# A change to a kernel

A Trainium2 kernel in raw Bass. Each change is traced through the code before it is run; then its result is given, and at the end why.

## The inputs

From the reference program:

~~~python
kernel_name = 'mk_xattn_seq_d2_seqx_r4_ddf4c1'
~~~

The reference program's inputs, by name, type and shape:

~~~text
x: float32 [4, 512, 256]
ctx_768: float32 [4, 1601, 192]
L0_xattn_Wq1: float32 [256, 1024]
L0_xattn_Wk1: float32 [256, 1024]
L0_xattn_Wv1: float32 [256, 1024]
L0_xattn_Wo1: float32 [1024, 256]
L0_xattn_bo1: float32 [256]
L0_xattn_Wq2: float32 [256, 1024]
L0_xattn_Wk2: float32 [192, 1024]
L0_xattn_Wv2: float32 [192, 1024]
L0_xattn_Wo2: float32 [1024, 256]
L0_xattn_bo2: float32 [256]
L0_xattn_Wp: float32 [256, 2048]
L0_xattn_bp: float32 [2048]
L0_xattn_Wf: float32 [1024, 256]
L0_xattn_bf: float32 [256]
L0_xattn_g1: float32 [256]
L0_xattn_b1: float32 [256]
L0_xattn_g2: float32 [256]
L0_xattn_b2: float32 [256]
L0_xattn_g3: float32 [256]
L0_xattn_b3: float32 [256]
L1_xattn_sq_w: float32 [256, 256]
L1_xattn_sk_w: float32 [256, 256]
L1_xattn_sv_w: float32 [256, 256]
L1_xattn_so_w: float32 [256, 256]
L1_xattn_so_b: float32 [256]
L1_xattn_cq_w: float32 [256, 256]
L1_xattn_ck_w: float32 [192, 256]
L1_xattn_cv_w: float32 [192, 256]
L1_xattn_co_w: float32 [256, 256]
L1_xattn_co_b: float32 [256]
L1_xattn_n1_g: float32 [256]
L1_xattn_n1_b: float32 [256]
L1_xattn_n2_g: float32 [256]
L1_xattn_n2_b: float32 [256]
L1_xattn_n3_g: float32 [256]
L1_xattn_n3_b: float32 [256]
L1_xattn_n4_g: float32 [256]
L1_xattn_n4_b: float32 [256]
L1_xattn_f1_w1: float32 [256, 1024]
L1_xattn_f1_b1: float32 [1024]
L1_xattn_f1_w2: float32 [1024, 256]
L1_xattn_f1_b2: float32 [256]
L1_xattn_f2_w1: float32 [256, 1024]
L1_xattn_f2_b1: float32 [1024]
L1_xattn_f2_w2: float32 [1024, 256]
L1_xattn_f2_b2: float32 [256]
~~~

## The kernel

This version passes the check below. Parts that the changes do not touch are left out, as marked.

~~~python
import math
from contextlib import ExitStack, suppress
from typing import Callable, NamedTuple
import concourse.bass as bass
from concourse import mybir
F32 = mybir.dt.float32
F32R = mybir.dt.float32r
ALU = mybir.AluOpType
ACT = mybir.ActivationFunctionType
AX = mybir.AxisListType
P = 128
B = 4
NQ = 512
DIM = 256
KT = DIM // P
CTX = 192
CROWS = 2 * P
CREST = CTX - P
SC = 1601
SCP = SC + 1
HEADS = 16
FF = 1024
FT = FF // P
W1_ = "L1_xattn_"
SBUF_ROOM = 205 * 1024
EPS = 1e-5
BANK = 512
class Attention:
    def __init__(self, name, layer, keys, cross):
        self.name, self.layer, self.keys, self.cross = name, layer, keys, cross
# ... lines 31 to 34 left out
        self.groups_b = HEADS // self.G
        self.NG = B * self.groups_b
# ... lines 37 to 40 left out
        self.scale = self.dh ** -0.5
# ... lines 42 to 44 left out
        self.rows = self.inner // self.groups_b
# ... lines 46 to 48 left out
        return [c for c in (2 * cp, 2 * cp + 1) if c < self.NC]
SELF0 = Attention("self0", 0, NQ, False)
# ... lines 51 to 61 stand in the diff
           ("L1_xattn_n1_g", 2), ("L1_xattn_n1_b", 2), ("L1_xattn_n2_g", 2), ("L1_xattn_n2_b", 2),
# ... lines 63 to 69 left out
def words(ap):
    return ap.bitcast(F32) if ap.dtype == F32R else ap
class Program:
    def __init__(self, nc, ins, out, keep):
        self.nc, self.ins, self.out, self.keep = nc, ins, out, keep
        self.phase_sems, self.old_sems, self.handles, self.old_handles = ExitStack(), ExitStack(), [], []
        self.done_sems, self.done_handles = ExitStack(), []
        def dram(name, shape, dt):
            return nc.dram_tensor(name, shape, dt, kind="Internal").ap()
# ... lines 79 to 93 left out
    def sbuf(self, name, shape, dt):
        return self.keep.enter_context(self.nc.sbuf_tensor(name, shape, dt))
    def sem(self, name):
        handle = self.phase_sems.enter_context(self.nc.semaphore(name))
        self.handles.append(handle)
        return handle
# ... lines 100 to 112 left out
    def clear(self, pool, handles):
        numbers = sorted(handle.num for handle in handles)
        first = 0
        for n in range(1, len(numbers) + 1):
            if n == len(numbers) or numbers[n] != numbers[n - 1] + 1:
                pool.sem_clear(range(numbers[first], numbers[n - 1] + 1))
                first = n
# ... lines 120 to 122 left out
def setup_phase(pr):
# ... lines 124 to 126 left out
    with ExitStack() as st:
        block = st.enter_context(nc.Block())
# ... lines 129 to 144 left out
def wide_projection(pr, name, attn, x_in, after=None, x_out=None, fill=False):
# ... lines 146 to 148 left out
    cross = a.cross
    ko = after[0].groups_b if after else 0
# ... lines 151 to 154 left out
    LAST = B - 1
    NX = 1 if after else 2
# ... lines 157 to 159 left out
    OP = 2
# ... lines 161 to 163 left out
    kvs = sorted(ks + vs, key=lambda step: (step[1] + 0.5) / len(ks if step[0] == "k" else vs))
# ... lines 165 to 167 left out
    def of(b, steps):
        return [(kind, m, b) for kind, m in steps] if 0 <= b < B else []
    front = [("after", 0), ("after", 1), ("residual", 0)]
    mean, var_, scale, shift = ([(kind, 0)] for kind in ("mean", "var", "scale", "shift"))
    context = [("context", 0), ("context", 1)]
    def sem(what):
        return pr.sem(f"{name}_{what}")
    w_raw = [sem(f"w_raw{s}") for s in range(8)]
    w_hi, w_split = sem("w_hi"), sem("w_split")
    x_loaded, x_stored, x_summed = ([sem(f"{what}{n}") for n in range(NX)] for what in
                                    ("x_loaded", "x_stored", "x_summed"))
    o_first, o_loaded = [sem(f"o_first{n}") for n in range(ko // OP)], sem("o_loaded")
    ctx_loaded, ctx_hi_done, ctx_split = sem("ctx_loaded"), sem("ctx_hi_done"), sem("ctx_split")
    d_tile, d_read, a_tile, a_read = sem("d_tile"), sem("d_read"), sem("a_tile"), sem("a_read")
# ... lines 182 to 188 left out
    with ExitStack() as st:
        def sb(what, shape, dt=F32):
            return st.enter_context(nc.sbuf_tensor(f"{name}_{what}", shape, dt))
        weights = []
        def weight(which, p, t, n):
            pair = [sb(f"{which}_{h}", [p, t, n], F32R) for h in ("hi", "lo")]
# ... lines 195 to 200 left out
        if after:
            wo = weight(after[1], P, ko, DIM)
            wq = weight(attn[3], P, KT, a.inner)
        x = [sb(f"x{n}", [P, KT, NQ]) for n in range(NX)]
        xc, sq = sb("xc", [P, KT, NQ]), sb("sq", [P, KT, NQ])
        ud = sq
        var = sb("var", [P, NQ])
        with nc.sbuf_tensor(f"{name}_k_raw", [P, 2, 1024], F32) as k_raw:
            pass
        sp_hi, sp_lo = sb("split_hi", [P, SPL, NQ], F32R), sb("split_lo", [P, SPL, NQ], F32R)
        with nc.sbuf_tensor(f"{name}_qv_raw", [P, 2 * NZ, 1024], F32) as qv_raw:
            pass
        z = [[sb(f"z{n}_{h}", [P, KT, NQ], F32R) for h in ("hi", "lo")] for n in range(NZ)]
        v_sb = sb("v_sb", [P, VPL, a.inner])
        if after:
            x_from = sb("x_from", [P, KT, NQ])
            o = [sb(f"o_{h}", [P, ko, NQ], F32R) for h in ("hi", "lo")]
        if cross:
            ctx_raw = sb("ctx_raw", [P, 2, SCP])
            c = [sb(f"c_{h}", [P, 2, SCP], F32R) for h in ("hi", "lo")]
# ... lines 221 to 226 left out
        pieces, split_by = [], {}
        for which, hi, lo, p, t, n in weights:
# ... lines 229 to 235 left out
        def split(first, last):
            return [("piece", i, 0) for i in range(split_by[first] if first else 0, split_by[last])]
        if after:
            parts = [[("load_o", n)] for n in range(ko // OP)]
            first = ks[:6] + [s for s in kvs if s not in ks[:6]]
# ... lines 241 to 272 left out
        block = st.enter_context(nc.Block())
        def product3(out, w, wsl, y, ysl, kts):
            n = 0
            for kt in range(kts):
                for wi, yi in ((0, 0), (0, 1), (1, 0)):
                    last = nc.tensor.matmul(out, w[wi][(slice(None), kt) + wsl], y[yi][(slice(None), kt) + ysl],
                                            start=(n == 0), stop=(n == 3 * kts - 1))
                    n += 1
            return last
# ... lines 282 to 291 left out
            def load_x(b):
                dst = x_from if after else x[b % NX]
                sp.dma_start(dst[:], x_in[b]).then_inc(x_loaded[b % NX], 16)
            def load_o(b):
                for h in range(2):
                    sp.dma_start(words(o[h][:]), pr.o[after[0].name][h][b * ko:(b + 1) * ko]
                                 .rearrange("g p n -> p g n")).then_inc(o_loaded, 16)
            def load_context(b):
                sp.dma_start(ctx_raw[:], pr.ins["ctx"][b]).then_inc(ctx_loaded, 16)
            def load_pieces(first, last):
                for _, i, _ in split(first, last):
                    sp.dma_start(pieces[i][3], pieces[i][0]).then_inc(w_raw[i], 16)
# ... lines 304 to 375 left out
        def _(pe):
            def free_d(step):
                if d_no[step] >= ND:
                    pe.wait_ge(d_read, d_no[step] - ND + 1)
                return d_bank(step)
# ... lines 381 to 384 left out
            for step in steps:
                kind, m, b = step
                if kind == "after" and b == 0:
                    if m:
                        continue
                    outs = [free_d(("after", t, b)) for t in range(KT)]
# ... lines 391 to 492 left out
        def _(dve):
            for step in steps:
# ... lines 495 to 498 left out
                if kind == "piece":
                    dve.wait_ge(w_hi, m + 1)
                    hi, lo, raw, stacked = pieces[m][1:]
# ... lines 502 to 511 left out
                        dve.wait_ge(d_tile, d_no["after", t, b] + 1)
                        nc.vector.scalar_tensor_tensor(out=xb[:, t, :], in0=d_bank(("after", t, b)),
                                                       scalar=pr.vcol(after[2], t), in1=x_from[:, t, :],
                                                       op0=ALU.add, op1=ALU.add).then_inc(x_summed[0], 1)
# ... lines 516 to 549 left out
                elif kind == "context":
                    dve.wait_ge(ctx_hi_done, KT * b + m + 1)
                    nc.vector.tensor_tensor(c[1][:, m], ctx_raw[:, m], c[0][:, m].bitcast(F32), ALU.subtract)\
                        .then_inc(ctx_split, 1)
                elif kind in ("q", "k"):
                    n, w = split_no[step], NQ if kind == "q" else k_place(m)[2]
                    dve.wait_ge(hi_done, n + 1)
# ... lines 557 to 571 stand in the diff
    slots = 3 if a.cross else 4
    shapes = {"k_stack": [P, 2, a.kp], "q_stack": [P, 2, NQ], "v": [P, a.NC, P]}
    return [n % slots for n in range(a.NG - slots, a.NG)], shapes
def narrow_regions(a):
    order, shapes = narrow_slots(a)
    slot = sum(tile_bytes(shape) for shape in shapes.values())
    dead = (len(order) - 1) * slot
    late = dead + slot + tile_bytes([P, 4, 4, BANK])
# ... lines 580 to 583 left out
def feed_phase(pr, name, after, ff, attn=None, x_in=None, x_out=None, before=None):
# ... lines 585 to 588 left out
    cross = a is not None and a.cross
    ko = after[0].groups_b
# ... lines 591 to 594 left out
    LAST = B - 1
# ... lines 596 to 601 left out
    def front(b):
        return [("after", 0, b), ("after", 1, b), ("residual", 0, b)] if b < B else []
    def norm(ln, b, part):
        return [(part, ln, b)] if 0 <= b < B else []
    def of(b, steps):
        return [(kind, m, b) for kind, m in steps] if 0 <= b < B else []
    def gates(b, m0, m1):
        return of(b, [("gate", m) for m in range(m0, m1)])
    kvs = sorted(ks + vs, key=lambda step: (step[1] + 0.5) / len(ks if step[0] == "k" else vs))
    outs = [("gate_end", 0), ("out", 0), ("out", 1), ("store_x", 0)]
# ... lines 612 to 624 left out
    def window_cross(b):
        held, now = (b, B) if b == LAST else (B, b if b else B)
        return (gates(b + 1, 0, 1) + norm(1, b, "mean") + of(b if b else B, [("context", 0)]) + gates(b + 1, 1, 2)
# ... lines 628 to 632 left out
                + of(b + 1, outs[1:2]) + norm(0, b + 2, "shift") + of(b + 1, outs[2:]))
    def takes_d(kind):
        return kind in ("after", "mean", "var", "q", "k", "out") or (kind == "gate" and geglu)
    def takes_a(kind):
        return kind in ("gate", "v")
    ND, NA = 4, 4
# ... lines 639 to 652 stand in the diff
    x_summed, centred = sem("x_summed"), sem("centred")
    squared, inverted, rooted, scaled = sem("squared"), sem("inverted"), sem("rooted"), sem("scaled")
    z_hi_done, z_done = sem("z_hi_done"), sem("z_done")
    u_hi, u_lo, hi_done = sem("u_hi"), sem("u_lo"), sem("hi_done")
# ... lines 657 to 659 left out
    with ExitStack() as st:
        room_at, room_ends = narrow_regions(before) if before else ({}, {})
        region_of = {what: region for region, tiles in FEED_PLACES.get(name, {}).items() for what in tiles}
        def put(what, shape, dt, at):
            with ExitStack() as below:
                if at:
                    below.enter_context(nc.sbuf_tensor(f"{name}_below_{what}", [P, at // 4], F32))
                return below.enter_context(nc.sbuf_tensor(f"{name}_{what}", shape, dt))
        def sb(what, shape, dt=F32):
            if not before:
                return st.enter_context(nc.sbuf_tensor(f"{name}_{what}", shape, dt))
            region = region_of.get(what, "top")
            at = room_at[region]
            room_at[region] += tile_bytes(shape)
            assert room_at[region] <= room_ends[region], (name, what, region)
            starts[what] = at
            return put(what, shape, dt, at)
# ... lines 677 to 679 left out
            pair = [sb(f"{which}_{h}", [p, t, n], F32R) for h in ("hi", "lo")]
            weights.append((which, pair[0], pair[1], p, t, n))
            return pair
        wo = weight(after[1], P, ko, DIM)
# ... lines 684 to 687 left out
        w2 = weight(ff[5], P, FT, DIM)
        if attn:
            wq = weight(attn[3], P, KT, a.inner)
            if not cross:
                wk = weight(attn[4], P, KT, a.inner)
                wv = weight(attn[5], P, KT, a.inner)
        x = [sb(f"x{n}", [P, KT, NQ]) for n in range(2)]
        x_from = sb("x_from", [P, KT, NQ])
        xc, sq = sb("xc", [P, KT, NQ]), sb("sq", [P, KT, NQ])
        ud = sq
# ... lines 698 to 710 stand in the diff
            sp_hi, sp_lo = sb("split_hi", [P, SPL, NQ], F32R), sb("split_lo", [P, SPL, NQ], F32R)
            v_sb = sb("v_sb", [P, VPL, a.groups_b * P])
            if cross:
                if not before:
                    with nc.sbuf_tensor(f"{name}_ctx_raw", [P, 2, SCP], F32) as ctx_raw:
                        pass
                c = [sb(f"c_{h}", [P, 2, SCP], F32R) for h in ("lo", "hi")][::-1]
                if before:
                    ctx_raw = put("ctx_raw", [P, 2, SCP], F32, starts["c_lo"])
# ... lines 720 to 724 left out
        pieces, split_by = [], {}
        for which, hi, lo, p, t, n in weights:
# ... lines 727 to 729 left out
            for t0 in range(0, t, step):
                for n0 in range(0, n, 1024):
                    t1, n1 = min(t, t0 + step), min(n, n0 + 1024)
                    stacked = for_context and t0 == 1
# ... lines 734 to 750 stand in the diff
            for b in range(B):
                steps += window_cross(b)
        elif attn:
            steps += norm(0, 0, "mean") + split(w_o, w_1) + norm(0, 0, "var") + split(w_1, w_last)
            steps += norm(0, 0, "scale") + norm(0, 0, "shift") + gates(0, 0, 4) + front(1) + gates(0, 4, 5)
            steps += norm(0, 1, "mean") + gates(0, 5, 7) + norm(0, 1, "var") + gates(0, 7, FT) + of(0, outs[:1])
            steps += norm(0, 1, "scale") + of(0, outs[1:2]) + norm(0, 1, "shift") + of(0, outs[2:])
# ... lines 758 to 766 stand in the diff
        d_no = {step: n for n, step in enumerate(s for s in steps if takes_d(s[0]))}
        a_no = {step: n for n, step in enumerate(s for s in steps if takes_a(s[0]))}
        split_no = {step: n for n, step in enumerate(s for s in steps if s[0] in "qk")}
        v_no = {step: n for n, step in enumerate(s for s in steps if s[0] == "v")}
        ln_no = {step[1:]: n for n, step in enumerate(s for s in steps if s[0] == "mean")}
# ... lines 772 to 776 left out
            return ps[:, ND + a_no[step] % NA, :]
# ... lines 778 to 797 stand in the diff
        def rest_of_piece(dve, m):
            dve.wait_ge(w_hi, m + 1)
            hi, lo, stacked = pieces[m][1], pieces[m][2], pieces[m][6]
            if stacked:
                nc.vector.tensor_tensor(hi[CREST:P], raw_piece(m)[CREST:P], hi[CREST:P].bitcast(F32),
# ... lines 803 to 812 stand in the diff
            for kt in range(kts):
                for wi, yi in ((0, 0), (0, 1), (1, 0)):
                    last = nc.tensor.matmul(out, w[wi][(slice(None), kt) + wsl], y[yi][(slice(None), kt) + ysl],
                                            start=(n == 0), stop=(n == 3 * kts - 1))
                    n += 1
            return last
        def product5(out, x_, xsl, y, ysl):
            pairs = [(x_[0][:, 0], y[0][:, 0]), (x_[0][:, 0], y[1][:, 0]), (x_[1][:, 0], y[0][:, 0]),
                     (x_[0][:, 1], y[0][:, 1])]
            rest = (x_[0], y[1]) if x_ is not c else (x_[1], y[0])
            pairs.append(tuple(t[:, 1] for t in rest))
            for n, (p_, r_) in enumerate(pairs):
                last = nc.tensor.matmul(out, p_[:, xsl], r_[:, ysl], start=(n == 0), stop=(n == 4))
            return last
        @block.sync
# ... lines 828 to 837 stand in the diff
                n, b = split_no[step], step[2]
                sp.wait_ge(d_read, d_no[step] + 1)
                for part, src in zip(scr, (sp_hi, sp_lo)):
                    flat = part.rearrange("(b g) r s -> b (g r) s", b=B)
                    sp.dma_start(flat[b, m * P:(m + 1) * P, c0:c0 + w], words(src[:, n % SPL, 0:w]))\
                        .then_inc(split_stored[n % SPL], 16)
            def load_pieces(first, last):
                for _, i, _ in split(first, last):
                    if i >= NR:
# ... lines 847 to 863 stand in the diff
                elif kind == "load_context":
                    sp.wait_ge(d_tile, ctx_last[b - 1] + 1)
                    sp.wait_ge(a_tile, v_last[b - 1] + 1)
                    load_context(b)
                elif kind == "store_x":
                    for t in ([slice(0, KT)] if b < LAST else [slice(t, t + 1) for t in range(KT)]):
                        sp.wait_ge(d_read, d_no["out", t.stop - 1, b] + 1)
                        sp.dma_start(x_out[b][:, t], x[b % 2][:, t]).then_inc(x_stored, 16)
# ... lines 872 to 886 left out
        @block.gpsimd
        def _(pool):
            if not before:
                pr.clear_old(pool)
            if attn:
                pad = v_sb[:].rearrange("p s (h m) -> p (s h) m", m=32)
                nc.gpsimd.memset(pad[:, :, 16:32], 0.0).then_inc(pad_done, 1)
                pool.wait_ge(pad_done, 1)
                nc.gpsimd.memset(pad[:, :, 16:17], 1.0).then_inc(pad_done, 1)
            if before:
                pool.wait_ge(x_stored, 16)
                pr.clear(pool, pr.done_handles)
        @block.tensor
        def _(pe):
            def free_d(step):
                if d_no[step] >= ND:
                    pe.wait_ge(d_read, d_no[step] - ND + 1)
                return d_bank(step)
            def free_a(step):
                if a_no[step] >= NA:
                    pe.wait_ge(a_read, a_no[step] - NA + 1)
                elif end and a_no[step] == NA - 1:
                    pe.wait_ge(*end.out_copied)
# ... lines 910 to 914 left out
            for step in steps:
                kind, m, b = step
                if kind == "after" and b == 0:
                    if m:
                        continue
                    pe.wait_ge(w_split, split_by[w_o])
                    if end:
                        pe.wait_ge(*end.maxima_read)
                    for kt in range(ko):
                        if kt % OP == 0:
                            pe.wait_ge(o_first[kt // OP], 32)
# ... lines 926 to 939 stand in the diff
                    else:
                        pe.wait_ge(x_summed, KT * (b + 1))
                    statistic(free_d(step), x[b % 2])
                elif kind == "var":
                    pe.wait_ge(squared, 2 * ln_no[m, b] + 2)
                    statistic(free_d(step), sq)
                elif kind == "gate":
                    if m == 0:
                        pe.wait_ge(w_split, split_by[w_1])
# ... lines 949 to 991 left out
        def _(act):
            def u_round(b, m):
                if m == 0 and b == 0:
                    act.wait_ge(w_split, len(pieces))
                if geglu:
                    act.wait_ge(d_read, d_no["gate", m, b] + 1)
                else:
                    act.wait_ge(a_read, a_no["gate", m, b] + 1)
                nc.scalar.copy(u[0][:, m, :], uf[:, gate_no(b, m) % GR, :]).then_inc(u_hi, 1)
# ... lines 1001 to 1010 stand in the diff
                        act.wait_ge(centred, 2 * ln_no[m, b] + n + 1)
                        nc.scalar.activation(sq[:, :, half], xc[:, :, half], ACT.Square).then_inc(squared, 1)
                elif kind == "scale":
                    for n, half in enumerate(HALVES):
                        act.wait_ge(inverted, 2 * ln_no[m, b] + n + 1)
                        nc.scalar.activation(var[:, half], var[:, half], ACT.Sqrt).then_inc(rooted, 1)
                elif kind == "shift":
                    if m == 0 and b:
                        act.wait_ge(a_tile, a_no["gate", FT - 1, b - 1] + 1)
                        if geglu:
                            act.wait_ge(d_tile, d_no["gate", FT - 1, b - 1] + 1)
# ... lines 1022 to 1032 left out
                elif kind == "gate":
                    g = gate_no(b, m)
                    act.wait_ge(a_tile, a_no[step] + 1)
                    if g >= GR and geglu:
                        act.wait_ge(d_read, d_no["gate", (g - GR) % FT, (g - GR) // FT] + 1)
                    elif g >= GR:
                        act.wait_ge(u_lo, g - GR + 1)
                    nc.scalar.activation(gate[:, g % GR, :], a_bank(step), ACT.Gelu,
                                         bias=pr.vcol(ff[4], FT * geglu + m)).then_inc(a_read, 1)
                    if m:
                        u_round(b, m - 1)
# ... lines 1044 to 1051 stand in the diff
                    if n >= SPL:
                        act.wait_ge(split_stored[n % SPL], 32 * (n // SPL))
                    nc.scalar.copy(sp_hi[:, n % SPL, 0:w], d_bank(step)[:, 0:w]).then_inc(hi_done, 1)
# ... lines 1055 to 1064 left out
        def _(dve):
            def u_low(b, m):
                dve.wait_ge(u_hi, gate_no(b, m) + 1)
                nc.vector.tensor_tensor(u[1][:, m, :], uf[:, gate_no(b, m) % GR, :], u[0][:, m, :].bitcast(F32),
                                        ALU.subtract).then_inc(u_lo, 1)
            for step in steps:
                kind, m, b = step
                xb = x[b % 2]
# ... lines 1073 to 1082 stand in the diff
                    if b >= 2:
                        dve.wait_ge(x_stored, 16 * (b - 1))
                    for t in range(KT):
                        dve.wait_ge(d_tile, d_no["after", t, b] + 1)
                        nc.vector.scalar_tensor_tensor(out=xb[:, t, :], in0=d_bank(("after", t, b)),
                                                       scalar=pr.vcol(after[2], t), in1=x_from[:, t, :],
# ... lines 1089 to 1091 left out
                elif kind == "mean":
                    mean = d_bank(step)
# ... lines 1094 to 1121 left out
                elif kind == "gate":
                    g = gate_no(b, m)
                    if geglu:
                        dve.wait_ge(a_read, a_no[step] + 1)
                        if g >= GR:
                            dve.wait_ge(u_lo, g - GR + 1)
                        nc.vector.scalar_tensor_tensor(
                            out=uf[:, g % GR, :], in0=d_bank(step), scalar=pr.vcol(ff[4], m), in1=gate[:, g % GR, :],
                            op0=ALU.add, op1=ALU.mult).then_inc(d_read, 1)
                    if m:
                        u_low(b, m - 1)
# ... lines 1133 to 1141 stand in the diff
                elif kind in ("q", "k"):
                    n, w = split_no[step], NQ if kind == "q" else k_place(m)[2]
                    dve.wait_ge(hi_done, n + 1)
                    nc.vector.tensor_tensor(sp_lo[:, n % SPL, 0:w], d_bank(step)[:, 0:w],
                                            sp_hi[:, n % SPL, 0:w].bitcast(F32), ALU.subtract).then_inc(d_read, 1)
def attend_narrow(pr, name, a, block, ahead):
    nc = pr.nc
    pr.join_phase()
    NC, KP, S, NB, NG = a.NC, a.kp, a.keys, a.NB, a.NG
    SLOTS = 3 if a.cross else 4
    RC = 4
    PAIRS = 2 * 4 * NB
    NI = 2 * PAIRS
# ... lines 1155 to 1157 left out
    OS = 3
    T = NG * NC
    HALF = NQ // 2
    LAST = a.chunk_rows(NC - 1)
# ... lines 1162 to 1181 left out
    def sem(what):
        return pr.sem(f"{name}_{what}")
    loaded = [sem(f"loaded{s}") for s in range(SLOTS)]
# ... lines 1185 to 1187 left out
    item_done, item_read, max_done, turned = sem("item_done"), sem("item_read"), sem("max_done"), sem("turned")
    max_stored, row_loaded = ([sem(f"{what}{n}") for n in range(2)] for what in ("max_stored", "row_loaded"))
    st_done, exp_done, pv_done, pv_copied = sem("st_done"), sem("exp_done"), sem("pv_done"), sem("pv_copied")
    den_loaded, inv_loaded = ([sem(f"{what}{s}") for s in range(OS)] for what in ("den_loaded", "inv_loaded"))
    inverted, inv_stored, divided = sem("inverted"), sem("inv_stored"), sem("divided")
    sums_turned, inv_turned = sem("sums_turned"), sem("inv_turned")
# ... lines 1194 to 1199 stand in the diff
        kst, qst, v = {}, {}, {}
# ... lines 1201 to 1207 left out
        o_hi, o_lo = sb("o_hi", [P, OS, NQ], F32R), sb("o_lo", [P, OS, NQ], F32R)
# ... lines 1209 to 1221 left out
        def _(sp):
# ... lines 1223 to 1274 left out
            def store(n):
# ... lines 1276 to 1279 left out
                for dst, src in zip(pr.o[a.name], (o_hi, o_lo)):
                    sp.dma_start(dst[n], words(src[:, n % OS, :])).then_inc(o_stored[n % OS], 16)
            def at(step, n):
                if 0 <= n < NG:
                    step(n)
# ... lines 1285 to 1290 stand in the diff
                store_maxima(1)
            def groups_done(n):
                sp.wait_ge(st_done, n * E)
                sp.wait_ge(pv_done, 2 * n * NC)
# ... lines 1295 to 1307 stand in the diff
                    at(load_v, i + SLOTS - 1)
                    at(store_inverses, i - 1)
# ... lines 1310 to 1319 stand in the diff
                else:
                    at(load_maxima, i + 1)
                    at(load_kq, i + SLOTS - 1)
# ... lines 1323 to 1330 stand in the diff
            nc.gpsimd.memset(row_max[:], 0.0).then_inc(pad_set, 1)
            def divide(i):
                pool.wait_ge(pv_copied, i + 1)
# ... lines 1334 to 1410 left out
        def _(act):
# ... lines 1412 to 1415 left out
            def raw_copy(i):
# ... lines 1417 to 1419 left out
                nc.scalar.copy(o_full[:, i % OS, :], pv[:]).then_inc(pv_copied, 1)
            def high_part(i):
# ... lines 1422 to 1425 left out
                if i >= OS:
# ... lines 1427 to 1432 stand in the diff
                    raw_copy(i - 1)
# ... lines 1434 to 1438 left out
                for m in range(4):
                    e = 4 * tau + m
# ... lines 1441 to 1447 stand in the diff
        @block.vector
        def _(dve):
            def turn(i):
                dve.wait_ge(item_read, (i + 1) * NI)
# ... lines 1452 to 1486 left out
            for tau in range(T):
# ... lines 1488 to 1492 left out
                if not a.cross and tau >= INVERT_AT and (tau - INVERT_AT) % NC == 0:
# ... lines 1494 to 1500 stand in the diff
            dve.wait_ge(inv_turned, 1 if a.cross else NG)
            nc.vector.tensor_tensor(o_full[:, last, :], o_full[:, last, :], inv[:, last, :], ALU.mult)\
                .then_inc(last_divided, 1)
            dve.wait_ge(o_hi_done, NG)
# ... lines 1505 to 1512 stand in the diff
    end = attend_narrow(pr, names[0], a, block, ahead)
    with suppress(StopIteration):
        stage.send(end)
def attend_wide(pr, name, a):
    nc = pr.nc
    pr.start_phase()
    NC, NCP, KP, S, NB, NG = a.NC, a.NCP, a.kp, a.keys, a.NB, a.NG
    SLOTS = 3 if a.cross else 5
    RC = 3 if a.cross else 4
    OS = 3 if a.cross else 4
    PAIRS = 4 * NB
    NI = 2 * PAIRS
# ... lines 1525 to 1528 left out
    LAST = a.chunk_rows(NC - 1)
# ... lines 1530 to 1555 left out
    def sem(what):
        return pr.sem(f"{name}_{what}")
    loaded = [sem(f"loaded{s}") for s in range(SLOTS)]
# ... lines 1559 to 1561 left out
    item_done, item_read, max_done, turned = sem("item_done"), sem("item_read"), sem("max_done"), sem("turned")
    max_stored, row_loaded = ([sem(f"{what}{n}") for n in range(2)] for what in ("max_stored", "row_loaded"))
    st_done, exp_done, pv_done, pv_copied = sem("st_done"), sem("exp_done"), sem("pv_done"), sem("pv_copied")
# ... lines 1565 to 1567 left out
    o_stored = [sem(f"o_stored{s}") for s in range(OS)]
    with ExitStack() as st:
        def sb(what, shape, dt=F32):
            return st.enter_context(nc.sbuf_tensor(f"{name}_{what}", shape, dt))
# ... lines 1572 to 1584 left out
        o_hi, o_lo = sb("o_hi", [P, OS, NQ], F32R), sb("o_lo", [P, OS, NQ], F32R)
# ... lines 1586 to 1588 left out
        block = st.enter_context(nc.Block())
# ... lines 1590 to 1892 left out
        pr = Program(nc, ins, out, keep)
# ... lines 1894 to 1901 left out
        for _ in feed_phase(pr, "p2", x_in=pr.x, x_out=pr.x, after=(CROSS0, w0 + "Wo2", w0 + "bo2"),
                      ff=("geglu", w0 + "g3", w0 + "b3", w0 + "Wp", w0 + "bp", w0 + "Wf", w0 + "bf"),
                      attn=(SELF1, w1 + "n1_g", w1 + "n1_b", w1 + "sq_w", w1 + "sk_w", w1 + "sv_w")):
# ... lines 1905 to 1923 left out
    ctx = _np.zeros((B, SCP, CROWS), arr["ctx_768"].dtype)
# ... lines 1925 to 1938 left out
    ins = {n: nc.dram_tensor(n + "_in", t.shape, _mybir.dt.from_np(t.dtype), kind="ExternalInput").ap()
           for n, t in arrays.items()}
# ... lines 1941 to 1945 left out
~~~

## The check

Each version is built for the chip and then run in the instruction-level simulator with its race detector on. The run must end, and the outputs must be finite and agree with the reference within bounds. A version can fail by a data race, a semaphore race, a deadlock, NaN or inf, wrong values, a read of memory that it has not written, or a refusal by the build. The simulator fills memory that was never written with NaN and refuses most reads of bytes that still belong to an earlier tile. The race detector takes semaphore waits and drains, with what follows from them, as order. Queue order serves between TensorE's matmuls and transposes, except in the row-tile case below; on another engine it does not order a compute instruction's write after an earlier compute instruction's read, whatever the distance. It also counts as data races, when nothing orders them, two engines on one PSUM bank and 32-partition quadrant, reads included; two matmuls from different row tiles of one tiling mode into one bank and quadrant; and two Pool instructions in which different Q7 cores both read or both write the same 16 partitions, the cores being counted from each operand's start partition. A wait on an engine's compute instruction covers its earlier compute instructions. Most reads of SBUF or PSUM bytes last written under another tensor's name are refused, padding included.

## Change 1, to the kernel above

~~~diff
--- before.py
+++ after.py
@@ -51,11 +51,11 @@
 CROSS0 = Attention("cross0", 0, SC, True)
 SELF1 = Attention("self1", 1, NQ, False)
 CROSS1 = Attention("cross1", 1, SC, True)
-FEED_PLACES = {"p3": {"dead": ("o_hi", "o_lo", "c_lo"),
+FEED_PLACES = {"p3": {"dead": ("o0_hi", "o0_lo", "x_from", "xc", "sq"),
                       "late": (W1_ + "f1_w1_hi", W1_ + "f1_w1_lo", W1_ + "f1_w2_hi", W1_ + "f1_w2_lo", "x0", "x1", "var"),
                       "tail": ("u_lo", "gate", W1_ + "cq_w_hi", W1_ + "cq_w_lo")},
-               "p4": {"dead": ("u_hi", "x_from", "o_hi", "o_lo", W1_ + "co_w_hi", W1_ + "co_w_lo"),
-                      "late": ("u_lo",)}}
+               "p4": {"dead": ("u_hi", "x_from", "o0_hi", "o0_lo", W1_ + "co_w_hi", W1_ + "co_w_lo"),
+                      "late": ("u_lo", "gate")}}
 VECTORS = [("L0_xattn_bo1", 2), ("L0_xattn_bo2", 2), ("L0_xattn_bp", 16), ("L0_xattn_bf", 2),
            ("L0_xattn_g1", 2), ("L0_xattn_b1", 2), ("L0_xattn_g2", 2), ("L0_xattn_b2", 2),
            ("L0_xattn_g3", 2), ("L0_xattn_b3", 2), ("L1_xattn_so_b", 2), ("L1_xattn_co_b", 2),
@@ -557,15 +557,14 @@
                     nc.vector.tensor_tensor(sp_lo[:, n % SPL, 0:w], d_bank(step)[:, 0:w],
                                             sp_hi[:, n % SPL, 0:w].bitcast(F32), ALU.subtract).then_inc(d_read, 1)
 class Ahead(NamedTuple):
-    load_first_x_and_o: Callable
-    load_first_pieces: Callable
-    load_first_context: Callable
-    round_first_piece: Callable
-    rest_of_first_piece: Callable
+    load_early: Callable
+    load_first: Callable
+    round_early: Callable
+    rest_of_early: Callable
 class End(NamedTuple):
     maxima_read: tuple
     out_copied: tuple
-    o_stored: list
+    stored_by: Callable
 def tile_bytes(shape):
     return 4 * math.prod(shape[1:])
 def narrow_slots(a):
@@ -639,14 +638,17 @@
     GR = 2 if geglu else 3
     SPL = 4 if cross else 3
     VPL = 8 if cross else 4
-    NR = 4 if before else 8
+    NR = 16 if before else 8
+    NO = 2 if before and not attn else 1
+    EARLY = 0
     OP = 2
     def sem(what):
         return pr.sem(f"{name}_{what}")
     w_hi, w_split = sem("w_hi"), sem("w_split")
-    x_loaded, o_loaded, x_stored = sem("x_loaded"), sem("o_loaded"), sem("x_stored")
+    x_loaded, x_stored = sem("x_loaded"), sem("x_stored")
+    o_loaded = [sem(f"o_loaded{n}") for n in range(NO)]
     o_first = [sem(f"o_first{n}") for n in range(ko // OP)]
-    w_raw = [sem(f"w_raw{s}") for s in range(NR)]
+    w_raw = [sem(f"w_raw{s}") for s in range(8 if not before else 10 if cross else 5)]
     ctx_loaded, ctx_hi_done, ctx_split = sem("ctx_loaded"), sem("ctx_hi_done"), sem("ctx_split")
     d_tile, d_read, a_tile, a_read = sem("d_tile"), sem("d_read"), sem("a_tile"), sem("a_read")
     HALVES = [slice(0, NQ // 2), slice(NQ // 2, NQ)]
@@ -698,13 +700,13 @@
         var = sb("var", [P, NQ])
         z = [[sb(f"z{ln}_{h}", [P, KT, NQ], F32R) for h in ("hi", "lo")] for ln in range(1 + bool(attn))]
         ln_vectors = [x_[1:3] for x_ in (ff, attn) if x_]
-        o = [sb(f"o_{h}", [P, ko, NQ], F32R) for h in ("hi", "lo")]
+        o = [[sb(f"o{n}_{h}", [P, ko, NQ], F32R) for h in ("hi", "lo")] for n in range(NO)]
         if not before:
             with nc.sbuf_tensor(f"{name}_w_raw", [P, NR, 1024], F32) as raw_rooms:
                 pass
         u = [sb(f"u_{h}", [P, FT, NQ], F32R) for h in ("hi", "lo")]
         if before:
-            raw_rooms = put("w_raw", [P, NR, 1024], F32, starts["u_hi"])
+            raw_rooms = put("w_raw", [P, 4, 1024], F32, starts["u_hi"])
         gate = sb("gate", [P, GR, NQ])
         uf = sb("uf", [P, GR, NQ]) if geglu else gate
         if attn:
@@ -734,17 +736,28 @@
                     pieces.append((src[:, t0:t1, n0:n1], hi[:, t0:t1, n0:n1], lo[:, t0:t1, n0:n1],
                                    p, t1 - t0, n1 - n0, stacked))
             split_by[which] = len(pieces)
+        if before:
+            EARLY = split_by[attn[5] if cross else after[1]]
+            big = [i for i in range(len(pieces)) if not (cross and 0 < i < EARLY)]
+            raw_at = {i: (n % 4, 0) for n, i in zip((0, *range(1 + cross, 9)), big)}
+            raw_at.update({i: (1, (i - 1) * 256) for i in range(len(pieces)) if i not in raw_at})
+            raw_after = [max((e for e in range(i) if raw_at[e][0] == raw_at[i][0] and i in big), default=None)
+                         for i in range(len(pieces))]
         def raw_piece(i):
             p, t, n = pieces[i][3:6]
+            if before:
+                room, first = raw_at[i]
+                return raw_rooms[0:p, room, first:first + t * n].rearrange("p (t n) -> p t n", t=t)
             return raw_rooms[0:p, i % NR, 0:t * n].rearrange("p (t n) -> p t n", t=t)
         def split(first, last):
             return [("piece", i, 0) for i in range(split_by[first] if first else 0, split_by[last])]
         w_o, w_1, w_last = after[1], ff[3], weights[-1][0]
         steps = split(None, w_o) + front(0)
         if cross:
-            steps += split(w_o, attn[5]) + norm(0, 0, "mean") + of(0, [("context", 0), ("context", 1)])
-            steps += norm(0, 0, "var") + of(0, kvs[:6]) + split(attn[5], w_last) + norm(0, 0, "scale")
-            steps += of(0, kvs[6:12]) + norm(0, 0, "shift") + of(0, kvs[12:]) + of(1, [("load_context", 0)])
+            steps += split(w_o, attn[5]) + of(0, kvs[:3]) + norm(0, 0, "mean") + of(0, kvs[3:7])
+            steps += norm(0, 0, "var") + of(0, kvs[7:12]) + norm(0, 0, "scale") + of(0, kvs[12:16])
+            steps += norm(0, 0, "shift") + split(attn[5], w_1) + of(0, kvs[16:]) + of(1, [("load_context", 0)])
+            steps += split(w_1, w_last)
             steps += front(1) + gates(0, 0, 2) + norm(0, 1, "mean") + gates(0, 2, 5) + norm(0, 1, "var")
             steps += gates(0, 5, FT) + of(0, outs[:1]) + norm(0, 1, "scale") + of(0, outs[1:2])
             steps += norm(0, 1, "shift") + of(0, outs[2:])
@@ -758,9 +771,9 @@
             for b in range(B):
                 steps += window_self(b)
         else:
-            steps += norm(0, 0, "mean") + norm(0, 0, "var") + split(w_o, w_last) + norm(0, 0, "scale")
-            steps += norm(0, 0, "shift") + gates(0, 0, 3) + front(1) + gates(0, 3, 4) + norm(0, 1, "mean")
-            steps += gates(0, 4, 6) + norm(0, 1, "var") + gates(0, 6, FT) + of(0, outs[:1]) + norm(0, 1, "scale")
+            steps += front(1)[:1] + norm(0, 0, "mean") + front(1)[1:] + norm(0, 0, "var") + split(w_o, w_last)
+            steps += norm(0, 0, "scale") + norm(0, 0, "shift") + gates(0, 0, 3) + norm(0, 1, "mean")
+            steps += gates(0, 3, 6) + norm(0, 1, "var") + gates(0, 6, FT) + of(0, outs[:1]) + norm(0, 1, "scale")
             steps += of(0, outs[1:2]) + norm(0, 1, "shift") + of(0, outs[2:])
             for b in range(LAST):
                 steps += window_plain(b)
@@ -778,20 +791,28 @@
         def gate_no(b, m):
             return b * FT + m
         block = st.enter_context(nc.Block())
-        def load_first_x_and_o(sp):
+        def load_piece(sp, i):
+            sp.dma_start(raw_piece(i), pieces[i][0]).then_inc(w_raw[i % NR], 16)
+        def load_early(sp):
+            for i in range(EARLY):
+                load_piece(sp, i)
+            if cross:
+                sp.dma_start(ctx_raw[:], pr.ins["ctx"][0]).then_inc(ctx_loaded, 16)
+        def load_first(sp):
             sp.dma_start(x_from[:], x_in[0]).then_inc(x_loaded, 16)
-            for _, i, _ in split(None, w_o):
-                sp.dma_start(raw_piece(i), pieces[i][0]).then_inc(w_raw[i], 16)
             for n, loaded in enumerate(o_first):
                 for h in range(2):
-                    sp.dma_start(words(o[h][:, n * OP:(n + 1) * OP]), pr.o[after[0].name][h][n * OP:(n + 1) * OP]
+                    sp.dma_start(words(o[0][h][:, n * OP:(n + 1) * OP]), pr.o[after[0].name][h][n * OP:(n + 1) * OP]
                                  .rearrange("g p n -> p g n")).then_inc(loaded, 16)
-        def load_first_pieces(sp):
-            for i in range(split_by[w_o], NR):
-                sp.dma_start(raw_piece(i), pieces[i][0]).then_inc(w_raw[i], 16)
-        def load_first_context(sp):
-            if cross:
-                sp.dma_start(ctx_raw[:], pr.ins["ctx"][0]).then_inc(ctx_loaded, 16)
+            for i in range(EARLY, len(pieces)):
+                if raw_after[i] is None:
+                    load_piece(sp, i)
+            for b in range(1, NO):
+                load_o(sp, b)
+        def load_o(sp, b):
+            for h in range(2):
+                sp.dma_start(words(o[b % NO][h][:]), pr.o[after[0].name][h][b * ko:(b + 1) * ko]
+                             .rearrange("g p n -> p g n")).then_inc(o_loaded[b % NO], 16)
         def round_piece(act, m):
             act.wait_ge(w_raw[m % NR], 16 * (m // NR + 1))
             nc.scalar.copy(pieces[m][1], raw_piece(m)).then_inc(w_hi, 1)
@@ -803,10 +824,27 @@
                                         ALU.subtract).then_inc(w_split, 1)
             else:
                 nc.vector.tensor_tensor(lo, raw_piece(m), hi.bitcast(F32), ALU.subtract).then_inc(w_split, 1)
+        def round_context(act, m, b):
+            act.wait_ge(ctx_loaded, 16 * (b + 1))
+            nc.scalar.copy(c[0][:, m], ctx_raw[:, m]).then_inc(ctx_hi_done, 1)
+        def rest_of_context(dve, m, b):
+            dve.wait_ge(ctx_hi_done, KT * b + m + 1)
+            nc.vector.tensor_tensor(c[1][:, m], ctx_raw[:, m], c[0][:, m].bitcast(F32), ALU.subtract)                .then_inc(ctx_split, 1)
+        def round_early(act):
+            for m in range(EARLY):
+                round_piece(act, m)
+            if cross:
+                for m in range(KT):
+                    round_context(act, m, 0)
+        def rest_of_early(dve):
+            for m in range(EARLY):
+                rest_of_piece(dve, m)
+            if cross:
+                for m in range(KT):
+                    rest_of_context(dve, m, 0)
         end = None
         if before:
-            end = yield block, Ahead(load_first_x_and_o, load_first_pieces, load_first_context,
-                                     lambda act: round_piece(act, 0), lambda dve: rest_of_piece(dve, 0))
+            end = yield block, Ahead(load_early, load_first, round_early, rest_of_early)
         tail_step = ("piece", split_by[ff[5]], 0) if FEED_PLACES.get(name, {}).get("tail") else None
         def product3(out, w, wsl, y, ysl, kts):
             n = 0
@@ -828,10 +866,6 @@
         def _(sp):
             def load_x(b):
                 sp.dma_start(x_from[:], x_in[b]).then_inc(x_loaded, 16)
-            def load_o(b):
-                for h in range(2):
-                    sp.dma_start(words(o[h][:]), pr.o[after[0].name][h][b * ko:(b + 1) * ko]
-                                 .rearrange("g p n -> p g n")).then_inc(o_loaded, 16)
             def load_context(b):
                 sp.dma_start(ctx_raw[:], pr.ins["ctx"][b]).then_inc(ctx_loaded, 16)
             def store_split(step, scr, m, c0, w):
@@ -847,17 +881,30 @@
                         sp.wait_ge(w_split, i - NR + 1)
                     sp.dma_start(raw_piece(i), pieces[i][0]).then_inc(w_raw[i % NR], 16)
             if before:
-                for i in range(NR, len(pieces)):
-                    sp.wait_ge(w_split, i - NR + 1)
-                    sp.dma_start(raw_piece(i), pieces[i][0]).then_inc(w_raw[i % NR], 16)
+                for i in range(EARLY, len(pieces)):
+                    if raw_after[i] is not None and raw_after[i] < EARLY:
+                        load_piece(sp, i)
             else:
-                load_first_x_and_o(sp)
+                load_x(0)
+                load_pieces(None, w_o)
+                for n, loaded in enumerate(o_first):
+                    for h in range(2):
+                        sp.dma_start(words(o[0][h][:, n * OP:(n + 1) * OP]), pr.o[after[0].name][h][n * OP:(n + 1) * OP]
+                                     .rearrange("g p n -> p g n")).then_inc(loaded, 16)
                 load_pieces(w_o, w_last)
             for step in steps:
                 kind, m, b = step
-                if kind == "after" and m == 1 and b < LAST:
+                if kind == "piece" and before and m >= EARLY:
+                    for i in range(EARLY, len(pieces)):
+                        if raw_after[i] == m:
+                            sp.wait_ge(w_split, m + 1)
+                            load_piece(sp, i)
+                elif kind == "after" and m == 1 and b + NO <= LAST:
+                    if end:
+                        for stored in end.stored_by((b + NO + 1) * ko):
+                            sp.wait_ge(*stored)
                     sp.wait_ge(d_tile, d_no[step] + 1)
-                    load_o(b + 1)
+                    load_o(sp, b + NO)
                 elif kind == "residual" and b < LAST:
                     sp.wait_ge(x_summed, KT * (b + 1))
                     load_x(b + 1)
@@ -926,14 +973,15 @@
                         for t in range(KT):
                             for wi, yi in ((0, 0), (0, 1), (1, 0)):
                                 last = nc.tensor.matmul(d_bank(("after", t, b)), wo[wi][:, kt, t * P:(t + 1) * P],
-                                                        o[yi][:, kt], start=(kt + wi + yi == 0),
+                                                        o[0][yi][:, kt], start=(kt + wi + yi == 0),
                                                         stop=(kt == ko - 1 and wi == 1))
                             if kt == ko - 1:
                                 last.then_inc(d_tile, 1)
                 elif kind == "after":
                     if m == 0:
-                        pe.wait_ge(o_loaded, 32 * b)
-                    product3(free_d(step), wo, (slice(m * P, (m + 1) * P),), o, (slice(None),), ko).then_inc(d_tile, 1)
+                        pe.wait_ge(o_loaded[b % NO], 32 * ((b + NO - 1) // NO))
+                    product3(free_d(step), wo, (slice(m * P, (m + 1) * P),), o[b % NO], (slice(None),), ko)\
+                        .then_inc(d_tile, 1)
                 elif kind == "mean":
                     if m:
                         pe.wait_ge(d_read, d_no["out", KT - 1, b] + 1)
@@ -1001,10 +1049,10 @@
             for step in steps:
                 kind, m, b = step
                 if step == tail_step:
-                    for stored in end.o_stored:
+                    for stored in end.stored_by(before.NG):
                         act.wait_ge(*stored)
                 if kind == "piece":
-                    if m or not before:
+                    if m >= EARLY:
                         round_piece(act, m)
                 elif kind == "mean":
                     for n, half in enumerate(HALVES):
@@ -1044,8 +1092,8 @@
                 elif kind == "gate_end":
                     u_round(b, FT - 1)
                 elif kind == "context":
-                    act.wait_ge(ctx_loaded, 16 * (b + 1))
-                    nc.scalar.copy(c[0][:, m], ctx_raw[:, m]).then_inc(ctx_hi_done, 1)
+                    if b or not before:
+                        round_context(act, m, b)
                 elif kind in ("q", "k"):
                     n, w = split_no[step], NQ if kind == "q" else k_place(m)[2]
                     act.wait_ge(d_tile, d_no[step] + 1)
@@ -1073,10 +1121,10 @@
                 if step in d_no and kind != "after":
                     dve.wait_ge(d_tile, d_no[step] + 1)
                 if step == tail_step:
-                    for stored in end.o_stored:
+                    for stored in end.stored_by(before.NG):
                         dve.wait_ge(*stored)
                 if kind == "piece":
-                    if m or not before:
+                    if m >= EARLY:
                         rest_of_piece(dve, m)
                 elif kind == "residual":
                     dve.wait_ge(x_loaded, 16 * (b + 1))
@@ -1133,9 +1181,8 @@
                 elif kind == "gate_end":
                     u_low(b, FT - 1)
                 elif kind == "context":
-                    dve.wait_ge(ctx_hi_done, KT * b + m + 1)
-                    nc.vector.tensor_tensor(c[1][:, m], ctx_raw[:, m], c[0][:, m].bitcast(F32), ALU.subtract)\
-                        .then_inc(ctx_split, 1)
+                    if b or not before:
+                        rest_of_context(dve, m, b)
                 elif kind == "out":
                     nc.vector.scalar_tensor_tensor(out=xb[:, m, :], in0=d_bank(step), scalar=pr.vcol(ff[6], m),
                                                    in1=xb[:, m, :], op0=ALU.add, op1=ALU.add).then_inc(d_read, 1)
@@ -1194,6 +1241,8 @@
     last_divided, last_low = sem("last_divided"), sem("last_low")
     o_hi_done, o_lo_done = sem("o_hi_done"), sem("o_lo_done")
     o_stored = [sem(f"o_stored{s}") for s in range(OS)]
+    def stored_by(groups):
+        return [(o_stored[s], 32 * len(range(s, groups, OS))) for s in range(OS)]
     with ExitStack() as st:
         def sb(what, shape, dt=F32):
             return st.enter_context(nc.sbuf_tensor(f"{name}_{what}", shape, dt))
@@ -1285,6 +1334,8 @@
             for n in range(SLOTS - 1):
                 load_kq(n)
                 load_v(n)
+                if n == 0 and not a.cross:
+                    ahead.load_early(sp)
             store_maxima(0)
             load_maxima(0)
             if not a.cross:
@@ -1295,13 +1346,9 @@
             for i in range(NG + 3):
                 if not a.cross and i == NG - 1:
                     groups_done(NG - 2)
-                    for n in range(a.groups_b):
-                        sp.wait_ge(o_stored[n % OS], 32 * (n // OS + 1))
-                    ahead.load_first_x_and_o(sp)
-                    ahead.load_first_pieces(sp)
-                elif not a.cross and i == NG:
-                    groups_done(NG - 1)
-                    ahead.load_first_context(sp)
+                    for stored in stored_by(a.groups_b):
+                        sp.wait_ge(*stored)
+                    ahead.load_first(sp)
                 if a.cross:
                     at(load_kq, i + SLOTS - 1)
                     at(load_sums, i - 1)
@@ -1310,10 +1357,10 @@
                     at(load_inverses, i - 1)
                     if i == NG - 1:
                         groups_done(NG - 1)
-                        for n in range(a.groups_b):
-                            sp.wait_ge(o_stored[n % OS], 32 * (n // OS + 1))
-                        ahead.load_first_x_and_o(sp)
-                        ahead.load_first_pieces(sp)
+                        for stored in stored_by(2 * a.groups_b):
+                            sp.wait_ge(*stored)
+                        ahead.load_early(sp)
+                        ahead.load_first(sp)
                     at(store_maxima, i + 1)
                     at(load_maxima, i + 1)
                     at(store, i - 1)
@@ -1323,8 +1370,6 @@
                     at(load_v, i + SLOTS - 1)
                     at(store_maxima, i + 2)
                     at(store, i - 3)
-            for s in range(OS):
-                sp.wait_ge(o_stored[s], 32 * len(range(s, NG, OS)))
         @block.gpsimd
         def _(pool):
             pr.clear_old(pool)
@@ -1427,6 +1472,8 @@
                     act.wait_ge(o_stored[i % OS], 32 * (i // OS))
                 nc.scalar.copy(o_hi[:, i % OS, :], o_full[:, i % OS, :]).then_inc(o_hi_done, 1)
             fill_rows()
+            if not a.cross:
+                ahead.round_early(act)
             for tau in range(T):
                 i, ch = divmod(tau, NC)
                 if ch == 1 and i:
@@ -1441,7 +1488,8 @@
                     act.wait_ge(st_done, e + 1)
                     nc.scalar.activation(prob[0:keys, tau % RC, m, :], ring[0:keys, score_place(e) % BANKS, :],
                                          ACT.Exp, scale=a.scale).then_inc(exp_done, 1)
-            ahead.round_first_piece(act)
+            if a.cross:
+                ahead.round_early(act)
             raw_copy(NG - 1)
             for i in range((T - 1 - HIGH_AT) // NC + 1, NG):
                 high_part(i)
@@ -1494,7 +1542,7 @@
                     invert_turned((tau - INVERT_AT) // NC)
             for i in range((T - 1 - INVERT_AT) // NC + 1, NG - 1):
                 invert(i)
-            ahead.rest_of_first_piece(dve)
+            ahead.rest_of_early(dve)
             turn_sums(NG - 1)
             invert_turned(NG - 1)
             last = (NG - 1) % OS
@@ -1505,8 +1553,7 @@
             nc.vector.tensor_tensor(o_lo[:, last, :], o_full[:, last, :], o_hi[:, last, :].bitcast(F32), ALU.subtract)\
                 .then_inc(last_low, 1)
     pr.end_join()
-    return End((item_read, NG * NI), (pv_copied, NG),
-               [(o_stored[s], 32 * len(range(s, NG, OS))) for s in range(OS)])
+    return End((item_read, NG * NI), (pv_copied, NG), stored_by)
 def narrow_then_feed(pr, names, a, **feed):
     stage = feed_phase(pr, names[1], before=a, **feed)
     block, ahead = next(stage)
~~~

### Trace

1. Hunks in order.
- FEED_PLACES: p3 "dead" becomes `("o0_hi", "o0_lo", "x_from", "xc", "sq")`, with `c_lo` (and so `ctx_raw`) going to "top". p4 renames o and moves `gate` to "late".
- Ahead/End: new callables, and `stored_by` in place of a list.
- Semaphores: `NR` 16 when `before`, 10 or 5 `w_raw` semaphores, `o_loaded` per buffer, `NO` 2 in p4.
- o becomes `o[n][h]`; `w_raw` keeps four rooms.
- Pieces: `EARLY`, `raw_at`, `raw_after`; the step order changes.
- Loads: `load_early`, `load_first`, `load_o`; context helpers; feed's sync loop; PE operands `o[b % NO]`.
- ACT/DVE: early pieces and context 0 are skipped in the feed.
- Attention: `stored_by`; `load_early` after group 0 in self; `load_first` at `i == NG - 1`; the `i == NG` branch and the final `o_stored` waits are removed; `round_early` and `rest_of_early` placed.

2. Are there enough `w_raw` semaphores and rooms? In p3, wo is 4*256 = 1024 words: one piece. The offsets `(i - 1) * 256` and the 10 semaphores fit four context pieces, so EARLY = 5. Then w1 has two pieces (5, 6), w2 two (7, 8) and wq one (9): ten in all. `big` = 0,5,6,7,8,9 zips with 0,2,3,4,5,6, giving rooms 0,2,3,0,1,2. Pieces 1 to 4 sit in room 1 at 0, 256, 512 and 768. `raw_after`: 7 after 0, 8 after 4, 9 after 5, the rest None. In p4 there are five pieces with EARLY 1, rooms 0,1,2,3,0, and piece 4 follows 0. With NR = 16, `i % NR` is i, below 10 and 5. Each semaphore gets 16 once, matching `16 * (m // NR + 1)`. Consistent.

3. Does the feed's `load_piece(sp, i)` for `raw_after[i] < EARLY`, which has no `w_split` wait, race with the DVE's read of the same room? The DVE runs `ahead.rest_of_early(dve)` before the last group's `last_divided` and `last_low`. The SP has by then issued the last store, which reads the last `o_lo` written with `.then_inc(last_low, 1)`. The store's own waits (1276 to 1279) are left out. If the store waits for its source, that wait covers the DVE's earlier instructions, and these waited for `w_hi`, hence for ACT. No fault is shown here.

4. Do the removed `o_stored` waits leave a reader of `pr.o` unordered? p3: after b = 0, 1, 2 the SP waits `stored_by` of 8, 12, 16 groups. p4: b = 0, 1 wait for 12 and 16, and `load_first` has `stored_by(2 * a.groups_b)` = 8 before it loads o[0] and o[1]. A later increment cannot fill a count early, since ACT reuses a slot only after `act.wait_ge(o_stored[i % OS], 32 * (i // OS))`. Tail tiles are guarded by `stored_by(before.NG)` on ACT and DVE. Those hold.

5. PE's `o_loaded[b % NO]` count: in p4, b = 1 waits 32*((1+1)//2) = 32 on semaphore 1; b = 2 waits 32*(3//2) = 32 on semaphore 0; b = 3 waits 64 on semaphore 1. The loads give exactly these. In p3 the count is 32*b as before. Fine.

6. Where do the p3 dead tiles now lie, and when is each free? `sb` takes `at = room_at[region]` and adds `tile_bytes`, in the order of the calls, not of the tuple. The code calls `x_from`, then `xc, sq`, and o only later. Each of the first three is 2*512*4 = 4096 bytes, so x_from is at 0, xc at 4096 and sq at 8192. o0_hi, with ko = 4, is 4*512*4 = 8192 bytes, at 12288 to 20480. o0_lo follows at 20480 to 28672, counted from the region's start.

7. What attention bytes are those? Self has four slots. `k_stack` [P, 2, 512] is 4096 bytes, taking kp as 512 for 512 keys. `q_stack` is 4096 and `v` [P, 4, P] is 2048, so a slot is 10240 and `dead` is 3*10240 = 30720. With NG = 16 the order is 12%4, 13%4, 14%4, 15%4 = 0, 1, 2, 3. Slot 0 (group 12) is 0 to 10240, slot 1 (group 13) 10240 to 20480, and slot 2 (group 14) 20480 to 30720. The room check passes at 28672. But o0_lo lies wholly in group 14's slot, over its k and q tiles in the order of `shapes`. Before the change o_hi and o_lo took 0 to 16384, the slots of groups 12 and 13 only. c_lo, reaching past 20480, had its load behind `groups_done(NG - 1)`.

8. Which wait stands before the load of o0_lo? At `i == NG - 1` = 15: `groups_done(NG - 2)`, that is `st_done` at 14*E and `pv_done` at 2*14*4 = 112. With E the 16 score increments of a group, both cover all of groups 0 to 13 but not all of group 14. Next comes `stored_by(a.groups_b)`, groups 0 to 3, then `ahead.load_first(sp)`. Its DMA `words(o[0][h][:, n * OP:(n + 1) * OP])` with h = 1 writes 20480 and upward.

9. Could another SP wait imply that group 14's scores are finished? At i = 14 the self branch makes `load_maxima(15)`, `load_kq(17)` (out of range), `load_v(17)`, `store_maxima(16)` and `store(11)`. Row maxima of group 15 come from the item matmuls, which run ahead of the scores, and store(11) concerns an earlier group. None names group 14's scores. Could PE have finished them by the time pv of tau 55 is done? Group 14 is taus 56 to 59, sixteen score banks. PSUM has eight banks in all, and a score bank is reused only after ACT's exp reads it, so sixteen scores cannot all be ahead of pv of tau 55 by that semaphore. Some of PE's reads of group 14's k and q are thus ordered with nothing against this DMA. The bodies of the SP's helpers are partly left out, but every call shown fits this reading.

10. Remaining places. In p4, `groups_done(NG - 1)` covers groups 13 and 14, the two dead slots of three, so `load_early` and `load_first` are safe there; o1 is in "top". `gate` in "late" is first written after `a_tile`, behind all of PE's attention work. In p3 `xc` and `sq` are written only in the feed. p3 "top" grows by 12816 - 12288 = 528 bytes; its end is in left-out lines, so no sum can be formed.

11. Weighing. The first thing met is the DMA into o0_lo in p3, writing group 14's k and q tiles while PE still has scores of group 14 to read, with only groups 0 to 13 waited for. It is an unordered write after read on any schedule. If the bytes land first, PE would also read another tensor's bytes, but the race itself is the likelier report. A space refusal in "top" is possible but unsupported. The forecast is a data race.

Verdict before the run: it fails with a data race (chance of passing: 10 in 100).

### Result

The version failed with a data race.

~~~text
RaceCondition: Single-core race (core 0)
WRITE(p3_o0_lo) without proper synchronization with prior op READ(a2_k_stack2) which is PE instruction #8693, but this WRITE is only synchronized with PE instructions through #8692. The current op is SDMA packets on HWDGE queue of SP (qSPDynamicHW) engines 0,1,2,3,4,5,6,7,8,9,10,11,12,13,14,15 (#1622 on engine 0).
Prior Instruction I-28664 :  PE Matmult wait:S[a2_exp_done]>=222 out=[dt.float32@a2_ring_set+512:[[3584, 128], [1, 512]]] in=[dt.float32r@a2_q_stack2_set:[[1024, 64], [1, 512]], dt.float32r@a2_k_stack2_set+128:[[1024, 64], [1, 128]]] start_tensor_calc=True stop_tensor_calc=True tile_size=(64, 128) tile_position=(0, 0)  update:S[a2_st_done]++1
Current Instruction I-27093 :  SP DMACopy out=[dt.float32@p3_o0_lo_set:[[2048, 128], [512, 2], [1, 512]]] in=[dt.float32@o_lo_self1_set:[[512, 128], [65536, 2], [1, 512]]] queue=qSPDynamicHW mode=Copy oob_is_err=True cce_op=AluOpType.bypass single_packet=False ant_dge_precooked=True  update:S[p3_o_first0]+=16
~~~

## Trying a fix

Steps 6 to 9 found this fault: `a2_k_stack2` is group 14's slot, and `groups_done(NG - 2)` leaves the reported score unordered before the `p3_o0_lo` load. A wait through group 14 fits the three-slot region. Separately, a `stored_by` wait after Pool's `pr.clear` likely meets cleared counts; it moves ahead of `store_x`.

~~~diff
--- before.py
+++ after.py
@@ -901,6 +901,6 @@
                             load_piece(sp, i)
                 elif kind == "after" and m == 1 and b + NO <= LAST:
-                    if end:
-                        for stored in end.stored_by((b + NO + 1) * ko):
+                    if end and b < 2:
+                        for stored in end.stored_by(before.NG if b else (NO + 1) * ko):
                             sp.wait_ge(*stored)
                     sp.wait_ge(d_tile, d_no[step] + 1)
@@ -1346,5 +1346,5 @@
             for i in range(NG + 3):
                 if not a.cross and i == NG - 1:
-                    groups_done(NG - 2)
+                    groups_done(NG - 1)
                     for stored in stored_by(a.groups_b):
                         sp.wait_ge(*stored)
~~~

The wait now covers groups 0 to 14, whose last three occupy the whole dead region. A deadlock is unlikely: group 14 needs at most the store of group 11, issued at i = 14. The full `stored_by` wait comes at b = 1, after every attention store was issued and before the first x store lets Pool clear. Left-out waits, the clearing list and the early loads remain the risk. Chance of passing: 77 in 100.

The patched version passed the check.

The reported race is gone: the wait now covers group 14. It adds more order than needed, since `x_from`, `o0_hi`, the pieces and `store(12)` wait too; part of the change's overlap with attention is given up. By step 6's offsets, holding back only the `o0_lo` loads would cover the reported slot; that was not run. The `b < 2` hunk guesses at left-out contents of `done_handles`, and the deadlock forecast at left-out waits; neither hunk ran alone. The patched version was not run on a chip.

## Why change 1 failed

The rule, taken from the code and the message: a load issued early may write only bytes whose last reader is ordered before it, here by its wait. Before the change, call order put both o tiles within the slots of groups 12 and 13, and `c_lo` loaded behind the later wait. A chip would be exposed too: the Trainium skill's architecture page calls unsynchronised access to the same memory a real hazard, and nothing held this DMA behind that PE read.

The trace in hindsight. Steps 6 to 9 decided it: call-order placement and a wait that stops at group 13. Step 7's reading of kp as 512 is confirmed by the operand's 1024-element row. Step 9's conclusion on group 14's scores rested on left-out PE lines and on a bank argument that does not follow: ACT's exp, not the pv matmul, frees a score bank, and with `RC = 4` places in `prob` the exps can run ahead of pv. The conclusion is right, and the message settles it. Step 3 was conditional on the left-out waits in `store`; the patched version keeps those piece loads as they were, and its run reported no race there. Step 4 weighed the counts but not Pool's `pr.clear`, and no run shows a fault there. Step 11's doubt about space in "top" is settled, since the failing version was built and ran.

To carry over. When tiles are packed over dying slots by a bump allocator, list their offsets in the order of the allocation calls. For each tile loaded early, check that the load's wait, or other order before it, covers the last reader of the bytes beneath it.
